# Residual chain of a gated scan layer and index-selected layers

A Trainium2 kernel in raw Bass, and a series of changes to it. Each change is traced through the code, then its result is given.

The kernel runs blocks of 512 tokens through a gated recurrent layer, and a second phase then applies layers whose weights are chosen by loaded indices. PE turns x tiles and weights against `ident` into PSUM; ACT copies out a high float32r part, DVE subtracts it for the low part, and each product is three matmuls. DVE runs the scans, Pool carries scan states and computes the normalisation scale, and SP issues most of the loads and stores. SP, PE, ACT and DVE each have a prologue for the first blocks and a `Fori` loop from block 2 to the last but one. All buffers are allocated once and reused by hand, so counted semaphores per tile or chunk are what orders the engines.

## The inputs

The reference program's inputs, by name, type and shape:

~~~text
x: float32 [2, 2048, 512]
condB_tauraws: float32 [2]
cond_256: float32 [2, 128]
condB_bn2: float32 [2]
cond_1024: float32 [2, 512]
itok_B_0_30: int32 [2]
itok_B_0_8: int32 [2]
itok_B_0_7: int32 [2]
L0_cond_tau_ctx: float32 []
L0_cond_Wg: float32 [512, 1024]
L0_cond_bg: float32 [512]
L0_cond_Wn1: float32 [128, 512]
L0_cond_bn1: float32 [128]
L0_cond_Wsoma: float32 [512, 512]
L0_cond_bsoma: float32 [512]
L0_cond_Wtemp: float32 [512, 512]
L0_cond_btemp: float32 [512]
L0_cond_Wout: float32 [512, 512]
L0_cond_gamma: float32 [512]
L0_cond_beta: float32 [512]
L1_cond_W: float32 [32, 512, 512]
L1_cond_b: float32 [32, 512]
L2_cond_W1: float32 [10, 512, 128]
L2_cond_b1: float32 [10, 128]
L2_cond_W2: float32 [10, 128, 512]
L2_cond_b2: float32 [10, 512]
L2_cond_gamma: float32 [10, 512]
L2_cond_beta: float32 [10, 512]
L3_cond_weight: float32 [8, 512, 512]
L3_cond_bias: float32 [8, 512]
~~~

## The kernel

This version passes the check below. Parts that the changes do not touch are left out, as marked.

~~~python
from contextlib import ExitStack
import concourse.bass as bass
from concourse import mybir
P = 128
BLK = 512
ALU = mybir.AluOpType
ACT = mybir.ActivationFunctionType
F32 = mybir.dt.float32
F32R = mybir.dt.float32r
I32 = mybir.dt.int32
EPS = 1e-5
def after(engine, semaphore, count):
    if not isinstance(count, int) or count > 0:
        engine.wait_ge(semaphore, count)
def residual_chain_kernel(nc: bass.Bass, t: dict, out: bass.AP):
    B, SEQ, E = t["x"].shape
    NC = E // P
    NBLK = B * SEQ // BLK
    PER_SEQ = SEQ // BLK
    TILES = BLK // P
    D = t["condB_tauraws"].shape[0]
    H = t["L0_cond_Wn1"].shape[0]
    A = t["L2_cond_W1"].shape[2]
    LAST = NBLK - 1
# ... lines 25 to 27 left out
    n_scratch = nc.dram_tensor("n_scratch", (NBLK, P, TILES, E), F32, kind="Internal").ap()
    xt_scratch = nc.dram_tensor("xt_scratch", (NBLK, P, NC, BLK), F32, kind="Internal").ap()
    mod_rows = nc.dram_tensor("mod_scratch", (D, BLK), F32, kind="Internal").ap()
    with ExitStack() as ctx:
        def sb(name, shape, dt=F32):
            return ctx.enter_context(nc.sbuf_tensor(name, shape, dt))
        def sem(name):
            return ctx.enter_context(nc.semaphore(name))
# ... lines 36 to 79 left out
        pt = [ctx.enter_context(nc.psum_tensor(f"pt{i}", [P, 512], F32)) for i in range(2)]
        pc = [ctx.enter_context(nc.psum_tensor(f"pc{i}", [P, 512], F32)) for i in range(2)]
        pm = [ctx.enter_context(nc.psum_tensor(f"pm{i}", [P, 512], F32)) for i in range(4)]
# ... lines 83 to 88 left out
        xt_out, n_out = sem("xt_out"), sem("n_out")
        small_in, wide_in = sem("small_in"), sem("wide_in")
        weight_in = [sem(f"weight_in{n}") for n in range(6)]
        idx_in = sem("idx_in")
        l1_in = [[sem(f"l1_in{b}{half}") for half in range(2)] for b in range(B)]
        l2_in, l3_in = ([sem(f"{n}{b}") for b in range(B)] for n in ("l2_in", "l3_in"))
        lw_in, b3_in = sem("lw_in"), sem("b3_in")
        yn_in, yx_in = sem("yn_in"), sem("yx_in")
        out_done = [sem(f"out_done{s}") for s in range(2)]
        setup_done, setup_v = sem("setup_done"), sem("setup_v")
        consts_v, consts_a = sem("consts_v"), sem("consts_a")
        w_turned, w_hi, w_lo = sem("w_turned"), sem("w_hi"), sem("w_lo")
        tx_done, h1_mm, u_mm, v_mm, mod_mm, soma_mm, wt_mm, wo_mm = (
            sem(n) for n in ("tx_done", "h1_mm", "u_mm", "v_mm", "mod_mm", "soma_mm", "wt_mm", "wo_mm"))
        xcopy, h1_gelu, h1_hi, soma_g, mod_raw, mod_t, z_t, temp_hi, gate_t, s_hi, ln_out = (
            sem(n) for n in ("xcopy", "h1_gelu", "h1_hi", "soma_g", "mod_raw", "mod_t", "z_t", "temp_hi",
                             "gate_t", "s_hi", "ln_out"))
        xlo, ctx_scan, z_sum, h1_lo, s_prod, s_lo, gated, prods, traces, blended, temp_lo, ln_stats, ln_mv = (
            sem(n) for n in ("xlo", "ctx_scan", "z_sum", "h1_lo", "s_prod", "s_lo", "gated", "prods", "traces",
# ... lines 108 to 146 left out
        def block_of(scratch, i):
            return scratch[bass.ds(i, 1)].rearrange("a p k e -> (a p) k e")
# ... lines 149 to 151 left out
            ("wg_x", t["L0_cond_Wg"][:, 0:E].rearrange("(n p) c -> p n c", p=P), stage_b),
            ("wsoma", t["L0_cond_Wsoma"].rearrange("(n p) c -> p n c", p=P), soma),
            ("wtemp", t["L0_cond_Wtemp"].rearrange("(n p) c -> p n c", p=P), stage_a),
            ("wout", t["L0_cond_Wout"].rearrange("(n p) c -> p n c", p=P), stage_a),
        ]
        WN1, WGC, WGX, WSOMA, WTEMP, WOUT = range(6)
        W_COUNT = [1, 4, 4, 4, 4, 4]
        W_SCALE = [1.0, 1.0, 1.0, 1.0, 1.0, 0.5]
        W_BEFORE = [sum(W_COUNT[:n]) for n in range(6)]
        BEHIND_U = [[(WGX, [0])], [(WGX, [1])], [(WGX, [2])], [(WGX, [3])]]
        BEHIND_V = [[(WSOMA, [0, 1])], [(WSOMA, [2, 3])], [(WTEMP, [0, 1])], [(WTEMP, [2, 3])]]
        def w_dest(n, k):
            if n == WN1:
                return (w[:, :, :].rearrange("p a b -> p (a b)") for w in (wn1_h, wn1_l))
            h, lo, at = [None, (wg_h, wg_l, NC), (wg_h, wg_l, 0), (ws_h, ws_l, 0), (wt_h, wt_l, 0),
                         (wo_h, wo_l, 0)][n]
            return h[:, at + k, :], lo[:, at + k, :]
        def last_block(j):
            return isinstance(j, int) and j == LAST
# ... lines 171 to 181 left out
        def _(sp):
            def load_weight(n):
                _, src, raw = L0W[n]
                if n == WTEMP:
                    sp.wait_ge(w_turned, W_BEFORE[WGC] + 4)
                if n == WOUT:
                    sp.wait_ge(w_turned, W_BEFORE[WTEMP] + 4)
                sp.dma_start(raw[:, :, :], src).then_inc(weight_in[n], 16)
            def load_x(i, j):
                if isinstance(i, int) and i == 0:
                    loaded = x_in[j] if j < 2 else first_in[j - 2]
                    sp.dma_start(x_first(j), tile_of(x_tiles, 0, j)).then_inc(loaded, 16)
                    return
                sp.wait_ge(tx_done, i * TILES + (j - 1))
                sp.dma_start(x_tok[:, j % 2, :], tile_of(x_tiles, i, j)).then_inc(x_in[j % 2], 16)
            def spread_mod(i):
                sp.wait_ge(mod_t, i + 1)
                sp.dma_start(mod_rows, h1[0:D, :]).then_inc(mod_out, 16)
                sp.wait_ge(mod_out, i * 16 + 16)
                sp.dma_start(mod[:, :, :], mod_rows.partition_broadcast(P)).then_inc(mod_in, 16)
            def store_xt(i):
                sp.wait_ge(xcopy, i * TILES + TILES)
                sp.dma_start(block_of(xt_scratch, i), x_t[:, :, :]).then_inc(xt_out, 16)
            def store_n(j):
                sp.wait_ge(ln_out, j * TILES + TILES)
                sp.dma_start(block_of(n_scratch, j), stage_a[:, :, :]).then_inc(n_out, 16)
            for j in range(TILES):
                load_x(0, j)
            load_weight(WN1)
            load_weight(WGC)
            with nc.allow_non_contiguous_dma(reason="bias columns, a few hundred words"):
                sp.dma_start(col_bn1[:, :], t["L0_cond_bn1"].rearrange("(p k) -> p k", k=1)).then_inc(small_in, 16)
                for n, src in (("bsoma", "L0_cond_bsoma"), ("bg", "L0_cond_bg"), ("btemp", "L0_cond_btemp"),
                               ("gamma", "L0_cond_gamma"), ("beta", "L0_cond_beta")):
                    sp.dma_start(cols[n][:, :], t[src].rearrange("(k p) -> p k", p=P)).then_inc(small_in, 16)
                for d in range(D):
                    sp.dma_start(blend[:, d, :], t["cond_1024"][d, :].rearrange("(k p) -> p k", p=P)).then_inc(small_in, 16)
            load_weight(WGX)
            load_weight(WSOMA)
            load_x(1, 0)
            load_x(1, 1)
            load_weight(WTEMP)
            store_xt(0)
            spread_mod(0)
            load_weight(WOUT)
            load_x(1, 2)
            load_x(1, 3)
            def step(i):
                load_x(i + 1, 0)
                load_x(i + 1, 1)
                store_xt(i)
                spread_mod(i)
                store_n(i - 1)
                load_x(i + 1, 2)
                load_x(i + 1, 3)
            step(1)
            with sp.Fori(2, LAST) as i:
                step(i)
            sp.wait_ge(idx_in, 48)
            which = [sp.value_load(idx[0:1, n:n + 1], min_val=0, max_val=m)
                     for n, m in enumerate([31, 31, 9, 9, 7, 7])]
            def cat(b):
                return which[b]
            def lang(b):
                return which[2 + b]
# ... lines 247 to 269 left out
            def load_xt_half(i, half):
                part = slice(2 * half, 2 * half + 2)
                sp.dma_start(ctx_t[:, part, :], block_of(xt_scratch, i)[:, part, :]).then_inc(yx_in, 16)
# ... lines 273 to 284 left out
            with nc.allow_non_contiguous_dma(reason="bias columns, a few hundred words"):
                for b in range(B):
                    sp.dma_start(seq["b1"][:, b, :], cols_of(t["L1_cond_b"], cat(b))).then_inc(lw_in, 16)
                    sp.dma_start(seq["lb1"][:, b, 0:1], cols_of(t["L2_cond_b1"], lang(b))).then_inc(lw_in, 16)
                    for n, src in (("b2", "L2_cond_b2"), ("gamma2", "L2_cond_gamma"), ("beta2", "L2_cond_beta")):
                        sp.dma_start(seq[n][:, b, :], cols_of(t[src], lang(b))).then_inc(lw_in, 16)
            sp.wait_ge(tx_done, NBLK * TILES)
            sp.wait_ge(n_out, 16)
            load_n_half(0, x_tok[:, :, :], 0)
            sp.wait_ge(s_hi, LAST * NC)
            sp.wait_ge(s_lo, LAST * NC)
            load_n_half(0, gate[:, :, :], 1)
            spread_mod(LAST)
            sp.wait_ge(xt_out, NBLK * 16)
            sp.wait_ge(prods, (LAST * NC + 2) * D)
            load_xt_half(0, 0)
            load_l1_half(0, 0)
            sp.wait_ge(prods, (LAST * NC + 4) * D)
            load_xt_half(0, 1)
            load_l1_half(0, 1)
            load_l2(0)
            store_n(LAST - 1)
            sp.wait_ge(temp_hi, NBLK * NC)
            sp.wait_ge(temp_lo, NBLK * NC)
            load_l3(0)
            sp.wait_ge(y_lo, NC)
            load_xt_half(1, 0)
            load_xt_half(1, 1)
            sp.wait_ge(s_prod, NBLK * NC)
            load_n_half(1, soma[:, 0:2, :], 0)
            load_n_half(1, soma[:, 2:4, :], 1)
# ... lines 316 to 330 left out
            def store_block(j):
                for k in range(TILES):
                    store_out(j, k)
            sp.wait_ge(wo_mm, NBLK * TILES)
            load_y(2)
            second_l3()
            store_block(0)
            second_l2()
            with sp.Fori(2, LAST) as i:
                load_y(i + 1)
                store_block(i - 1)
            store_block(LAST - 1)
            store_block(LAST)
            for s in range(2):
                sp.wait_ge(out_done[s], 16 * 2 * NBLK)
        @block.gpsimd
        def _(pool):
            nc.gpsimd.memset(ident[:, :], 0.0).then_inc(pool_step, 1)
            pool.wait_ge(pool_step, 1)
            nc.gpsimd.affine_select(out=ident[:, :], in_=ident[:, :], compare_op=ALU.not_equal, fill=1.0,
                                    base=0, pattern=[[-1, P]], channel_multiplier=1).then_inc(setup_done, 1)
            with nc.allow_non_contiguous_dma(reason="bias columns, a few hundred words"):
                pool.dma_start(col_wn2[:, :], t["cond_256"].rearrange("d p -> p d")).then_inc(wide_in, 16)
                pool.dma_start(col_bn2[0:D, :], t["condB_bn2"].rearrange("(d k) -> d k", k=1)).then_inc(wide_in, 16)
                pool.dma_start(taus[:, 0:1], t["L0_cond_tau_ctx"].partition_broadcast(P)).then_inc(wide_in, 16)
                pool.dma_start(taus[:, 1:1 + D], t["condB_tauraws"].partition_broadcast(P)).then_inc(wide_in, 16)
            for n, src in enumerate(("itok_B_0_30", "itok_B_0_8", "itok_B_0_7")):
                pool.dma_start(idx[0:1, 2 * n:2 * n + 2], t[src].rearrange("(a k) -> a k", a=1)).then_inc(idx_in, 16)
            eps, minus_half, minus_three, half = (const[:, q, :] for q in range(4))
            for c, value in ((eps, EPS), (minus_half, -0.5), (minus_three, -3.0), (half, 0.5)):
                nc.gpsimd.memset(c, value).then_inc(pool_step, 1)
            pool.wait_ge(pool_step, 5)
            def norm_scale(at, j, have_mv, done):
                v, y, q = newton[:, 0, :], newton[:, 1, :], newton[:, 2, :]
                pool.wait_ge(have_mv, j * TILES + TILES)
                nc.gpsimd.tensor_tensor(v, mv[:, :, 1], eps, ALU.add).then_inc(pool_step, 1)
                nc.gpsimd.tensor_tensor(nbias[:, :], mv[:, :, 0], half, ALU.mult).then_inc(pool_step, 1)
                pool.wait_ge(pool_step, at + 1)
                nc.gpsimd.tensor_tensor(y, v, minus_half, ALU.pow).then_inc(pool_step, 1)
                pool.wait_ge(pool_step, at + 3)
                nc.gpsimd.tensor_tensor(q, y, y, ALU.mult).then_inc(pool_step, 1)
                pool.wait_ge(pool_step, at + 4)
                nc.gpsimd.tensor_tensor(q, q, v, ALU.mult).then_inc(pool_step, 1)
                pool.wait_ge(pool_step, at + 5)
                nc.gpsimd.tensor_tensor(q, q, minus_three, ALU.add).then_inc(pool_step, 1)
                pool.wait_ge(pool_step, at + 6)
                nc.gpsimd.tensor_tensor(q, q, y, ALU.mult).then_inc(pool_step, 1)
                pool.wait_ge(pool_step, at + 7)
                nc.gpsimd.tensor_tensor(rstd[:, :], q, minus_half, ALU.mult).then_inc(pool_step, 1)
                nc.gpsimd.tensor_tensor(nbias[:, :], q, nbias[:, :], ALU.mult).then_inc(done, 1)
                pool.wait_ge(pool_step, at + 8)
                pool.wait_ge(done, j + 1)
            def norm1_scale(j):
                norm_scale(j * 8 + 5, j, ln_mv, ln_rstd)
            def norm2_scale(j):
                norm_scale(j * 8 + (5 + NBLK * 8), j, ln2_mv, ln2_rstd)
            def carry_context(i, k):
                pool.wait_ge(ctx_scan, i * NC + NC)
                nc.gpsimd.tensor_tensor(carry[:, 0, :], ctx_t[:, :, BLK - 1],
                                        keep[:, k:k + 1].to_broadcast([P, NC]),
                                        ALU.mult).then_inc(ctx_carry, 1)
            def carry_traces(i, m, k):
                pool.wait_ge(traces, i * (D * NC) + (m + 1) * D)
                nc.gpsimd.tensor_tensor(carry[:, 1:1 + D, m], stage_b[:, m % 2::2, BLK - 1],
                                        keep[:, k:k + 1].to_broadcast([P, D]),
                                        ALU.mult).then_inc(tr_carry, 1)
            def step(i, first=False, ends=False):
                k = 0 if ends else 1
                carry_context(i, k)
                for m in range(NC - 1):
                    carry_traces(i, m, k)
                if not first:
                    norm1_scale(i - 1)
                carry_traces(i, NC - 1, k)
# ... lines 405 to 446 left out
        def _(pe):
            def product(acc, pairs, start=True, stop=True):
                n = len(pairs)
                for q, (ah, al, bh, bl) in enumerate(pairs):
                    nc.tensor.matmul(acc, ah, bh, start=start and q == 0, stop=False)
                    nc.tensor.matmul(acc, ah, bl, start=False, stop=False)
                    last = nc.tensor.matmul(acc, al, bh, start=False, stop=stop and q == n - 1)
                return last
            def turn(acc, sources, stop=True):
                for q, src in enumerate(sources):
                    last = nc.tensor.matmul(acc[:, q * P:(q + 1) * P], src, ident[:, :], is_transpose=True,
                                            start=(q == 0), stop=stop and (q == 3), skip_group_check=True)
                return last
            def out_cols(m):
                return slice(m * P, (m + 1) * P)
            def prepare(n, chunks):
                pe.wait_ge(weight_in[n], 16)
                raw = L0W[n][2]
                for k in chunks:
                    c = W_BEFORE[n] + k
                    if c >= 4:
                        pe.wait_ge(w_hi, c - 3)
                        pe.wait_ge(w_lo, c - 3)
                    pieces = ([raw[:, 0, out_cols(q)] for q in range(4)] if n == WN1 else
                              [raw[:, q, out_cols(k)] for q in range(4)])
                    turn(pm[c % 4], pieces).then_inc(w_turned, 1)
            def prepare_behind(lists, m):
                for n, chunks in lists[m]:
                    prepare(n, chunks)
            def ready(n):
                pe.wait_ge(w_hi, W_BEFORE[n] + W_COUNT[n])
                pe.wait_ge(w_lo, W_BEFORE[n] + W_COUNT[n])
            def turn_x(i, k):
                if isinstance(i, int) and i == 0:
                    pe.wait_ge(x_in[k] if k < 2 else first_in[k - 2], 16)
                else:
                    pe.wait_ge(x_in[k % 2], (i * 2 + k // 2) * 16)
                if k == 0:
                    after(pe, mod_raw, i)
                if k == 1:
                    after(pe, soma_g, i * NC - 2)
                if k >= 2:
                    pe.wait_ge(xcopy, i * TILES + (k - 1))
                src = x_first(k) if isinstance(i, int) and i == 0 else x_tok[:, k % 2, :]
                turn(pt[k % 2], [src[:, out_cols(c)] for c in range(NC)]).then_inc(tx_done, 1)
            def of_x(wh, wl, at, o):
                return [(wh[:, at + c, o], wl[:, at + c, o], x_h[:, c, :], x_l[:, c, :]) for c in range(NC)]
            def h1_product(i):
                pe.wait_ge(xcopy, i * TILES + TILES)
                pe.wait_ge(xlo, i * TILES + TILES)
                product(pt[0][:, :], of_x(wn1_h, wn1_l, 0, slice(0, H))).then_inc(h1_mm, 1)
            def u_chunk(i, m):
                if m == 1:
                    after(pe, soma_g, i * NC - 1)
                if m == 2:
                    after(pe, soma_g, i * NC)
                if m == 3:
                    pe.wait_ge(ctx_scan, i * NC + 1)
                product(u_bank[m][:, :], of_x(wg_h, wg_l, NC, out_cols(m))).then_inc(u_mm, 1)
            def mod_product(i):
                pe.wait_ge(h1_hi, i + 1)
                pe.wait_ge(h1_lo, i + 1)
                product(pt[0][0:D, :], [(wn2_h[:, :], wn2_l[:, :], h_h[:, :], h_l[:, :])]).then_inc(mod_mm, 1)
            def v_chunk(i, m):
                if m < 3:
                    pe.wait_ge(ctx_scan, i * NC + (m + 2))
                else:
                    pe.wait_ge(z_sum, i * NC + 1)
                product(v_bank[m][:, :], of_x(wg_h, wg_l, 0, out_cols(m))).then_inc(v_mm, 1)
            def soma_chunk(i, m):
                if m < 3:
                    pe.wait_ge(z_sum, i * NC + (m + 2))
                else:
                    pe.wait_ge(soma_g, i * NC + 1)
                product(s_bank[m][:, :], of_x(ws_h, ws_l, 0, out_cols(m))).then_inc(soma_mm, 1)
            def temp_product(j, chunks):
                for c in chunks:
                    pe.wait_ge(temp_hi, j * NC + (c + 1))
                    pe.wait_ge(temp_lo, j * NC + (c + 1))
                    for m in range(NC):
                        if c == 0:
                            after(pe, ln_out, j * TILES + (m - 3))
                        o = out_cols(m)
                        nc.tensor.matmul(pm[m][:, :], wt_h[:, c, o], t_h[:, c, :], start=(c == 0), stop=False)
                        nc.tensor.matmul(pm[m][:, :], wt_h[:, c, o], t_l[:, c, :], start=False, stop=False)
                        last = nc.tensor.matmul(pm[m][:, :], wt_l[:, c, o], t_h[:, c, :], start=False,
                                                stop=(c == NC - 1))
                        if c == NC - 1:
                            last.then_inc(wt_mm, 1)
            def out_product(j, k):
                if k == 0:
                    pe.wait_ge(gate_t, j * NC + NC)
                    pe.wait_ge(s_hi, j * NC + NC)
                    pe.wait_ge(s_lo, j * NC + NC)
                tok = out_cols(k)
                product(pm[k][:, :], [(s_h[:, c, tok], s_l[:, c, tok], wo_h[:, c, :], wo_l[:, c, :])
                                      for c in range(NC)]).then_inc(wo_mm, 1)
            def step_end(i):
                for m in range(NC):
                    v_chunk(i, m)
                for k in range(TILES):
                    out_product(i - 1, k)
                for m in range(NC):
                    soma_chunk(i, m)
            def step(i):
                temp_product(i - 1, (0, 1))
                turn_x(i, 2)
                turn_x(i, 3)
                temp_product(i - 1, (2, 3))
                h1_product(i)
                u_chunk(i, 0)
                u_chunk(i, 1)
                mod_product(i)
                u_chunk(i, 2)
                u_chunk(i, 3)
                step_end(i)
            def next_x(i):
                turn_x(i + 1, 0)
                turn_x(i + 1, 1)
            pe.wait_ge(setup_done, 1)
            for k in range(TILES):
                turn_x(0, k)
            prepare(WN1, [0])
            ready(WN1)
            h1_product(0)
            prepare(WGC, range(NC))
            ready(WGC)
            for m in range(NC):
                u_chunk(0, m)
                prepare_behind(BEHIND_U, m)
                if m == 1:
                    pe.wait_ge(consts_v, 2)
                    mod_product(0)
            ready(WGX)
            for m in range(NC):
                v_chunk(0, m)
                prepare_behind(BEHIND_V, m)
            ready(WSOMA)
            for m in range(NC):
                soma_chunk(0, m)
            next_x(0)
            prepare(WOUT, range(NC))
            ready(WOUT)
            temp_product(0, (0, 1))
            turn_x(1, 2)
            turn_x(1, 3)
            h1_product(1)
            u_chunk(1, 0)
            u_chunk(1, 1)
            mod_product(1)
            temp_product(0, (2, 3))
            u_chunk(1, 2)
            u_chunk(1, 3)
            step_end(1)
            next_x(1)
            with pe.Fori(2, LAST) as i:
                step(i)
                next_x(i)
            step(LAST)
            def turn_l3(b, k, bank):
                pe.wait_ge(l3_eye, (b + 1) * NC)
                if k >= 2:
                    pe.wait_ge(l3_hi, b * NC + k - 1)
                    pe.wait_ge(l3_lo, b * NC + k - 1)
                turn(bank, [l3_raw[:, q, out_cols(k)] for q in range(4)]).then_inc(l3_turned, 1)
            def turn_y(i, c, shared=False):
                if c == 0:
                    pe.wait_ge(yn_in, i * 32 + 32)
# ... lines 615 to 618 left out
                turn(pt[c % 2], [n_tile(i, k)[:, out_cols(c)] for k in range(TILES)]).then_inc(ty_done, 1)
            def l1_product(i, b, m, between=None):
                if m == 0:
                    pe.wait_ge(y_hi, i * NC + NC)
# ... lines 623 to 631 left out
                if between:
                    between()
                product(pc[m % 2][:, :], pairs[2:], start=False).then_inc(l1_mm, 1)
            def w1_product(i, b):
                if isinstance(i, int):
# ... lines 637 to 644 left out
                pe.wait_ge(x2_lo, i * NC + NC)
                product(pc[0][:, :], pairs[3:], start=False).then_inc(w1_mm, 1)
            def xx_product(i, b, k):
                if k == 0:
# ... lines 649 to 777 left out
        def _(act):
            def prepare(n, chunks):
                for k in chunks:
                    c = W_BEFORE[n] + k
                    hi, _ = w_dest(n, k)
                    act.wait_ge(w_turned, c + 1)
                    nc.scalar.activation(hi, pm[c % 4][:, :], ACT.Identity, scale=W_SCALE[n]).then_inc(w_hi, 1)
            def prepare_behind(lists, m):
                for n, chunks in lists[m]:
                    prepare(n, chunks)
            def copy_x(i, k):
                tok = slice(k * P, (k + 1) * P)
                act.wait_ge(tx_done, i * TILES + (k + 1))
                if k == 0:
                    after(act, soma_mm, i * NC)
                    after(act, gated, i * NC)
                    after(act, xt_out, i * 16)
                src = pt[k % 2][:, :].rearrange("p (c q) -> p c q", c=NC)
                nc.scalar.activation(x_h[:, :, tok], src, ACT.Identity)
                nc.scalar.activation(x_t[:, :, tok], src, ACT.Identity).then_inc(xcopy, 1)
            def hidden(i):
                act.wait_ge(h1_mm, i + 1)
                after(act, h1_lo, i)
                after(act, mod_out, i * 16)
                nc.scalar.activation(h1[:, :], pt[0][:, :], ACT.Gelu, bias=col_bn1[:, 0:1]).then_inc(h1_gelu, 1)
                act.wait_ge(h1_gelu, i + 1)
                after(act, mod_mm, i)
                nc.scalar.activation(h_h[:, :], h1[:, :], ACT.Identity).then_inc(h1_hi, 1)
# ... lines 806 to 814 left out
            def gates(j, between=None):
                gate_tanh(j, 0)
                gate_tanh(j, 1)
                gated_soma_hi(j, 0)
                gate_tanh(j, 2)
                gated_soma_hi(j, 1)
                gate_tanh(j, 3)
                if between:
                    between()
                gated_soma_hi(j, 2)
                gated_soma_hi(j, 3)
            def soma_gelu(i, m):
                act.wait_ge(soma_mm, i * NC + (m + 1))
                after(act, s_prod, i * NC + (m - 3))
                nc.scalar.activation(soma[:, m, :], s_bank[m][:, :], ACT.Gelu,
                                     bias=cols["bsoma"][:, m:m + 1]).then_inc(soma_g, 1)
            def mod_tanh(i):
                act.wait_ge(mod_mm, i + 1)
                nc.scalar.activation(h1[0:D, :], pt[0][0:D, :], ACT.Tanh, bias=col_bn2[0:D, 0:1],
                                     scale=0.5).then_inc(mod_raw, 1)
                act.wait_ge(mod_raw, i + 1)
                nc.scalar.activation(h1[0:D, :], h1[0:D, :], ACT.Identity, bias=col_two[0:D, 0:1]).then_inc(mod_t, 1)
            def z_tanh(i, m):
                act.wait_ge(z_sum, i * NC + (m + 1))
                nc.scalar.activation(ctx_t[:, m, :], ctx_t[:, m, :], ACT.Tanh, bias=cols["bg"][:, m:m + 1],
                                     scale=0.5).then_inc(z_t, 1)
            def temporal_hi(i, m):
                after(act, wt_mm, i * NC)
                act.wait_ge(blended, i * NC + (m + 1))
                nc.scalar.activation(t_h[:, m, :], tr0[:, m % 2, :], ACT.Identity).then_inc(temp_hi, 1)
            def normalise1(j, k):
# ... lines 846 to 848 left out
                nc.scalar.activation(stage_a[:, k, :], pm[k][:, :], ACT.Identity, bias=nbias[:, k:k + 1],
                                     scale=rstd[:, k:k + 1]).then_inc(ln_out, 1)
            def traces_part(i, last=False):
                z_tanh(i, 0)
                z_tanh(i, 1)
                z_tanh(i, 2)
                temporal_hi(i, 0)
                z_tanh(i, 3)
                temporal_hi(i, 1)
                soma_gelu(i, 0)
                soma_gelu(i, 1)
                temporal_hi(i, 2)
                normalise1(i - 1, 0)
                normalise1(i - 1, 1)
                soma_gelu(i, 2)
                normalise1(i - 1, 2)
                normalise1(i - 1, 3)
                soma_gelu(i, 3)
                if not last:
                    copy_x(i + 1, 0)
                temporal_hi(i, 3)
                if not last:
                    copy_x(i + 1, 1)
            def step(i, last=False):
                copy_x(i, 2)
                copy_x(i, 3)
                gates(i - 1, lambda: hidden(i))
                mod_tanh(i)
                traces_part(i, last)
            for k in range(TILES):
                copy_x(0, k)
            prepare(WN1, [0])
            prepare(WGC, range(NC))
            act.wait_ge(consts_v, 1)
            nc.scalar.activation(alpha[:, :], taus[:, :], ACT.Tanh, scale=-0.5).then_inc(consts_a, 1)
            nc.scalar.activation(w_blend[:, :, :], dblend[:, :, :], ACT.Tanh, scale=0.5).then_inc(consts_a, 1)
            hidden(0)
            prepare_behind(BEHIND_U, 0)
            prepare_behind(BEHIND_U, 1)
            mod_tanh(0)
            prepare_behind(BEHIND_U, 2)
            prepare_behind(BEHIND_U, 3)
            for m in range(NC):
                z_tanh(0, m)
                prepare_behind(BEHIND_V, m)
            soma_gelu(0, 0)
            soma_gelu(0, 1)
            temporal_hi(0, 0)
            soma_gelu(0, 2)
            soma_gelu(0, 3)
            copy_x(1, 0)
            temporal_hi(0, 1)
            prepare(WOUT, [0, 1])
            copy_x(1, 1)
            prepare(WOUT, [2, 3])
            copy_x(1, 2)
            copy_x(1, 3)
            hidden(1)
            temporal_hi(0, 2)
            mod_tanh(1)
            temporal_hi(0, 3)
            gates(0)
            traces_part(1)
            with act.Fori(2, LAST) as i:
                step(i)
            step(LAST, last=True)
            def linear_hi(b, chunks):
                for k in chunks:
                    act.wait_ge(l1_eye, b * NC + k + 1)
                    nc.scalar.activation(l1_w(b)[0][:, k, :], l1_raw[b][:, k, :], ACT.Identity).then_inc(l1_hi, 1)
            def adapter_hi(b):
# ... lines 920 to 944 left out
            def x3_hi_part(j, m):
                after(act, l3_mm, j * TILES)
                act.wait_ge(x3_sum, j * NC + (m + 1))
                nc.scalar.activation(t_h[:, m, :], gate[:, m % 2, :], ACT.Identity).then_inc(x3_hi, 1)
            def relu_part(i, b):
                act.wait_ge(w1_mm, i + 1)
# ... lines 951 to 955 left out
            def normalise(i, k):
                act.wait_ge(ln2_rstd, i + 1)
                after(act, tn_done, i * NC)
                nc.scalar.activation(stage_a[:, k, :], pm[k][:, :], ACT.Identity, bias=nbias[:, k:k + 1],
                                     scale=rstd[:, k:k + 1]).then_inc(n2_act, 1)
            def step2(i, b, nxt, weights=False, adapter=False):
                x2_parts(i, b, 0)
                if adapter:
# ... lines 964 to 1030 left out
        def _(dve):
            def f32(ap):
                return ap.bitcast(F32)
            def prepare(n, chunks):
                for k in chunks:
                    c = W_BEFORE[n] + k
                    hi, lo = w_dest(n, k)
                    dve.wait_ge(w_hi, c + 1)
                    nc.vector.scalar_tensor_tensor(lo, pm[c % 4][:, :], W_SCALE[n], f32(hi), ALU.mult,
                                                   ALU.subtract).then_inc(w_lo, 1)
            def prepare_behind(lists, m):
                for n, chunks in lists[m]:
                    prepare(n, chunks)
            def x_lo_part(i, k):
                tok = slice(k * P, (k + 1) * P)
                dve.wait_ge(xcopy, i * TILES + (k + 1))
                nc.vector.tensor_tensor(x_l[:, :, tok], x_t[:, :, tok], f32(x_h[:, :, tok]),
                                        ALU.subtract).then_inc(xlo, 1)
            def scan_context(i, c):
                dve.wait_ge(u_mm, i * NC + (c + 1))
                if c == 0:
                    after(dve, ctx_carry, i)
                nc.vector.tensor_tensor_scan(ctx_t[:, c, :], alpha[:, 0:1].to_broadcast([P, BLK]), u_bank[c][:, :],
                                             carry[:, 0, c:c + 1], ALU.mult, ALU.add).then_inc(ctx_scan, 1)
            def hidden_lo(i):
                dve.wait_ge(h1_hi, i + 1)
                after(dve, mod_mm, i)
                nc.vector.tensor_tensor(h_l[:, :], h1[:, :], f32(h_h[:, :]), ALU.subtract).then_inc(h1_lo, 1)
# ... lines 1059 to 1068 left out
            def gates(j, between=None):
                gate_soma(j, 0)
                gate_soma(j, 1)
                gated_soma_lo(j, 0)
                gate_soma(j, 2)
                gated_soma_lo(j, 1)
                gate_soma(j, 3)
                if between:
                    between()
                gated_soma_lo(j, 2)
                gated_soma_lo(j, 3)
# ... lines 1080 to 1089 left out
            def modulate(i, m):
                dve.wait_ge(gated, i * NC + (m + 1))
                dve.wait_ge(mod_in, i * 16 + 16)
                after(dve, tr_carry, i * NC + (m - 1))
                after(dve, temp_lo, i * NC + (m - 1))
                for d, tr in enumerate((tr0, tr1)):
                    nc.vector.scalar_tensor_tensor(tr[:, m % 2, :], mod[:, d, :], w_blend[:, d, m:m + 1],
                                                   ctx_t[:, m, :], ALU.mult, ALU.mult).then_inc(prods, 1)
            def scan_traces(i, m):
                for d, tr in enumerate((tr0, tr1)):
                    dve.wait_ge(prods, i * (D * NC) + (m * D + d + 1))
                    nc.vector.tensor_tensor_scan(tr[:, m % 2, :], alpha[:, 1 + d:2 + d].to_broadcast([P, BLK]),
                                                 tr[:, m % 2, :], carry[:, D - d, m:m + 1], ALU.mult,
                                                 ALU.add).then_inc(traces, 1)
            def blend_traces(i, m):
                dve.wait_ge(traces, i * (D * NC) + (m + 1) * D)
                dve.wait_ge(tr_carry, i * NC + (m + 1))
                nc.vector.tensor_tensor(tr0[:, m % 2, :], tr0[:, m % 2, :], tr1[:, m % 2, :],
                                        ALU.add).then_inc(blended, 1)
            def temporal_lo(i, m):
                after(dve, wt_mm, i * NC)
                dve.wait_ge(temp_hi, i * NC + (m + 1))
                nc.vector.tensor_tensor(t_l[:, m, :], tr0[:, m % 2, :], f32(t_h[:, m, :]),
                                        ALU.subtract).then_inc(temp_lo, 1)
            def norm_stats(j, k):
# ... lines 1115 to 1118 left out
                nc.vector.bn_aggr(mv[:, k, :], stats[:, k, :]).then_inc(ln_mv, 1)
            def traces_part(i, last=False):
                gate_sum(i, 0)
                gate_x(i, 0)
                modulate(i, 0)
                gate_sum(i, 1)
                scan_traces(i, 0)
                gate_sum(i, 2)
                gate_x(i, 1)
                modulate(i, 1)
                blend_traces(i, 0)
                gate_sum(i, 3)
                scan_traces(i, 1)
                temporal_lo(i, 0)
                norm_stats(i - 1, 0)
                gate_x(i, 2)
                modulate(i, 2)
                blend_traces(i, 1)
                norm_stats(i - 1, 1)
                scan_traces(i, 2)
                norm_stats(i - 1, 2)
                norm_stats(i - 1, 3)
                temporal_lo(i, 1)
                gate_x(i, 3)
                modulate(i, 3)
                blend_traces(i, 2)
                scan_traces(i, 3)
                temporal_lo(i, 2)
                blend_traces(i, 3)
                if not last:
                    x_lo_part(i + 1, 0)
                temporal_lo(i, 3)
                if not last:
                    x_lo_part(i + 1, 1)
            def step(i, last=False):
                x_lo_part(i, 2)
                x_lo_part(i, 3)
                gates(i - 1, lambda: hidden_lo(i))
                for c in range(NC):
                    scan_context(i, c)
                traces_part(i, last)
            nc.vector.memset(keep[:, :], 1.0).then_inc(setup_v, 1)
            nc.vector.memset(carry[:, :, :], 0.0).then_inc(setup_v, 1)
            nc.vector.memset(col_two[:, :], 2.0).then_inc(setup_v, 1)
            dve.wait_ge(setup_v, 3)
            nc.vector.memset(keep[:, 0:1], 0.0).then_inc(setup_v, 1)
            for k in range(TILES):
                x_lo_part(0, k)
            prepare(WN1, [0])
            prepare(WGC, range(NC))
            dve.wait_ge(small_in, 16 * 8)
            dve.wait_ge(wide_in, 16 * 4)
            for d in range(D):
                nc.vector.tensor_tensor(dblend[:, d, :], blend[:, d, :], blend[:, 1 - d, :],
                                        ALU.subtract).then_inc(setup_v, 1)
            nc.vector.tensor_scalar(cols["bg"][:, :], cols["bg"][:, :], 0.5, None, ALU.mult).then_inc(setup_v, 1)
            nc.vector.tensor_scalar(cols["btemp"][:, :], cols["btemp"][:, :], 0.5, None, ALU.mult).then_inc(setup_v, 1)
            nc.vector.tensor_scalar(col_bn2[0:D, :], col_bn2[0:D, :], 0.5, None, ALU.mult).then_inc(consts_v, 1)
            dve.wait_ge(consts_a, 2)
            nc.vector.tensor_scalar(alpha[:, :], alpha[:, :], 0.5, 0.5, ALU.mult, ALU.add).then_inc(setup_v, 1)
            nc.vector.tensor_scalar(w_blend[:, :, :], w_blend[:, :, :], 0.125, 0.125, ALU.mult,
                                    ALU.add).then_inc(setup_v, 1)
            dve.wait_ge(setup_v, 8 + D)
            nc.vector.tensor_scalar(wn2_h[:, :], col_wn2[:, :], 1.0, None, ALU.mult).then_inc(setup_v, 1)
            dve.wait_ge(setup_v, 9 + D)
            nc.vector.tensor_tensor(wn2_l[:, :], col_wn2[:, :], f32(wn2_h[:, :]), ALU.subtract).then_inc(consts_v, 1)
# ... lines 1185 to 1197 left out
            gate_sum(0, 3)
            gate_x(0, 2)
            scan_traces(0, 0)
            prepare_behind(BEHIND_V, 3)
            gate_x(0, 3)
            modulate(0, 1)
            blend_traces(0, 0)
            scan_traces(0, 1)
            temporal_lo(0, 0)
            modulate(0, 2)
            blend_traces(0, 1)
            x_lo_part(1, 0)
            prepare(WOUT, [0, 1])
            x_lo_part(1, 1)
            prepare(WOUT, [2, 3])
            temporal_lo(0, 1)
            scan_traces(0, 2)
            modulate(0, 3)
            x_lo_part(1, 2)
            x_lo_part(1, 3)
            blend_traces(0, 2)
            scan_traces(0, 3)
            hidden_lo(1)
            temporal_lo(0, 2)
            blend_traces(0, 3)
            scan_context(1, 0)
            temporal_lo(0, 3)
            scan_context(1, 1)
            gates(0)
            scan_context(1, 2)
            scan_context(1, 3)
            traces_part(1)
            with dve.Fori(2, LAST) as i:
                step(i)
            step(LAST, last=True)
            def biases():
                dve.wait_ge(lw_in, 16 * 5 * B)
                nc.vector.tensor_tensor(seq["b1b2"][:, :, :], seq["b1"][:, :, :], seq["b2"][:, :, :], ALU.add)
                nc.vector.tensor_tensor(seq["beta_b2"][:, :, :], seq["beta2"][:, :, :], seq["b2"][:, :, :],
                                        ALU.subtract).then_inc(bias_done, 1)
            def subject_lo(b, k, bank):
# ... lines 1239 to 1257 left out
            def x3_sum_part(j, b, m):
# ... lines 1259 to 1263 left out
                nc.vector.scalar_tensor_tensor(gate[:, m % 2, :], n2_bank(j, m)[:, :], seq["gamma2"][:, b, m:m + 1],
                                               soma[:, m, :], ALU.mult, ALU.add).then_inc(x3_sum, 1)
            def x3_lo_part(j, m):
                after(dve, l3_mm, j * TILES)
# ... lines 1268 to 1390 left out
_INS = ['x', 'condB_tauraws', 'cond_256', 'condB_bn2', 'cond_1024', 'itok_B_0_30', 'itok_B_0_8', 'itok_B_0_7',
# ... lines 1392 to 1395 left out
def kernel(**inputs):
# ... lines 1397 to 1402 left out
    for name in _INS:
# ... lines 1404 to 1407 left out
        args[name] = nc.dram_tensor(f"in_{name}_dram", a.shape, _mybir.dt.from_np(a.dtype), kind="ExternalInput").ap()
    x = arrays["in_x_dram"]
    out = nc.dram_tensor("out_0_dram", x.shape, _mybir.dt.from_np(x.dtype), kind="ExternalOutput").ap()
# ... lines 1411 to 1414 left out
~~~

## The check

Each version is built for the chip and then run in the instruction-level simulator with its race detector on. The run must end, and the outputs must be finite and agree with the reference within bounds. A version can fail by a data race (a PSUM bank conflict among them), a semaphore race, a deadlock, NaN or inf, wrong values, a read of memory that it has not written, or a refusal by the build. The simulator fills memory that was never written with NaN and refuses most reads of bytes that still belong to an earlier tile.

## Change 1, to the kernel above

This one passes the check and is taken as given; a later change starts from it.

~~~diff
--- before.py
+++ after.py
@@ -491,10 +491,14 @@
                 turn(pt[k % 2], [src[:, out_cols(c)] for c in range(NC)]).then_inc(tx_done, 1)
             def of_x(wh, wl, at, o):
                 return [(wh[:, at + c, o], wl[:, at + c, o], x_h[:, c, :], x_l[:, c, :]) for c in range(NC)]
-            def h1_product(i):
+            def h1_product(i, between=None):
                 pe.wait_ge(xcopy, i * TILES + TILES)
                 pe.wait_ge(xlo, i * TILES + TILES)
-                product(pt[0][:, :], of_x(wn1_h, wn1_l, 0, slice(0, H))).then_inc(h1_mm, 1)
+                pairs = of_x(wn1_h, wn1_l, 0, slice(0, H))
+                product(pt[0][:, :], pairs[:2], stop=False)
+                if between:
+                    between()
+                product(pt[0][:, :], pairs[2:], start=False).then_inc(h1_mm, 1)
             def u_chunk(i, m):
                 if m == 1:
                     after(pe, soma_g, i * NC - 1)
@@ -541,9 +545,11 @@
                 tok = out_cols(k)
                 product(pm[k][:, :], [(s_h[:, c, tok], s_l[:, c, tok], wo_h[:, c, :], wo_l[:, c, :])
                                       for c in range(NC)]).then_inc(wo_mm, 1)
-            def step_end(i):
+            def step_end(i, first=False):
                 for m in range(NC):
                     v_chunk(i, m)
+                if first:
+                    ready(WOUT)
                 for k in range(TILES):
                     out_product(i - 1, k)
                 for m in range(NC):
~~~

## Change 2, on top of change 1

This one passes the check and is taken as given; later changes start from it.

~~~diff
--- before.py
+++ after.py
@@ -158,7 +158,7 @@
         W_COUNT = [1, 4, 4, 4, 4, 4]
         W_SCALE = [1.0, 1.0, 1.0, 1.0, 1.0, 0.5]
         W_BEFORE = [sum(W_COUNT[:n]) for n in range(6)]
-        BEHIND_U = [[(WGX, [0])], [(WGX, [1])], [(WGX, [2])], [(WGX, [3])]]
+        BEHIND_U = [[(WGX, [0])], [(WGX, [1, 2])], [(WGX, [3])], []]
         BEHIND_V = [[(WSOMA, [0, 1])], [(WSOMA, [2, 3])], [(WTEMP, [0, 1])], [(WTEMP, [2, 3])]]
         def w_dest(n, k):
             if n == WN1:
@@ -231,9 +231,9 @@
                 load_x(i + 1, 1)
                 store_xt(i)
                 spread_mod(i)
-                store_n(i - 1)
                 load_x(i + 1, 2)
                 load_x(i + 1, 3)
+                store_n(i - 1)
             step(1)
             with sp.Fori(2, LAST) as i:
                 step(i)
@@ -574,8 +574,7 @@
                 turn_x(0, k)
             prepare(WN1, [0])
             ready(WN1)
-            h1_product(0)
-            prepare(WGC, range(NC))
+            h1_product(0, lambda: prepare(WGC, range(NC)))
             ready(WGC)
             for m in range(NC):
                 u_chunk(0, m)
@@ -591,19 +590,21 @@
             for m in range(NC):
                 soma_chunk(0, m)
             next_x(0)
-            prepare(WOUT, range(NC))
-            ready(WOUT)
-            temp_product(0, (0, 1))
+            ready(WTEMP)
+            temp_product(0, (0,))
             turn_x(1, 2)
             turn_x(1, 3)
+            temp_product(0, (1,))
             h1_product(1)
             u_chunk(1, 0)
             u_chunk(1, 1)
+            temp_product(0, (2, 3))
             mod_product(1)
-            temp_product(0, (2, 3))
             u_chunk(1, 2)
             u_chunk(1, 3)
-            step_end(1)
+            pe.wait_ge(gate_t, NC)
+            prepare(WOUT, range(NC))
+            step_end(1, first=True)
             next_x(1)
             with pe.Fori(2, LAST) as i:
                 step(i)
@@ -890,10 +891,9 @@
             nc.scalar.activation(w_blend[:, :, :], dblend[:, :, :], ACT.Tanh, scale=0.5).then_inc(consts_a, 1)
             hidden(0)
             prepare_behind(BEHIND_U, 0)
+            mod_tanh(0)
             prepare_behind(BEHIND_U, 1)
-            mod_tanh(0)
             prepare_behind(BEHIND_U, 2)
-            prepare_behind(BEHIND_U, 3)
             for m in range(NC):
                 z_tanh(0, m)
                 prepare_behind(BEHIND_V, m)
@@ -904,16 +904,14 @@
             soma_gelu(0, 3)
             copy_x(1, 0)
             temporal_hi(0, 1)
-            prepare(WOUT, [0, 1])
             copy_x(1, 1)
-            prepare(WOUT, [2, 3])
             copy_x(1, 2)
             copy_x(1, 3)
             hidden(1)
             temporal_hi(0, 2)
-            mod_tanh(1)
             temporal_hi(0, 3)
-            gates(0)
+            gates(0, lambda: mod_tanh(1))
+            prepare(WOUT, range(NC))
             traces_part(1)
             with act.Fori(2, LAST) as i:
                 step(i)
@@ -1213,25 +1211,24 @@
             modulate(0, 2)
             blend_traces(0, 1)
             x_lo_part(1, 0)
-            prepare(WOUT, [0, 1])
+            temporal_lo(0, 1)
             x_lo_part(1, 1)
-            prepare(WOUT, [2, 3])
-            temporal_lo(0, 1)
-            scan_traces(0, 2)
             modulate(0, 3)
             x_lo_part(1, 2)
             x_lo_part(1, 3)
+            scan_traces(0, 2)
             blend_traces(0, 2)
             scan_traces(0, 3)
-            hidden_lo(1)
             temporal_lo(0, 2)
             blend_traces(0, 3)
+            hidden_lo(1)
+            temporal_lo(0, 3)
             scan_context(1, 0)
-            temporal_lo(0, 3)
             scan_context(1, 1)
             gates(0)
             scan_context(1, 2)
             scan_context(1, 3)
+            prepare(WOUT, range(NC))
             traces_part(1)
             with dve.Fori(2, LAST) as i:
                 step(i)
~~~

## Change 3, on top of change 2

~~~diff
--- before.py
+++ after.py
@@ -205,9 +205,11 @@
             def store_n(j):
                 sp.wait_ge(ln_out, j * TILES + TILES)
                 sp.dma_start(block_of(n_scratch, j), stage_a[:, :, :]).then_inc(n_out, 16)
-            for j in range(TILES):
-                load_x(0, j)
+            load_x(0, 0)
+            load_x(0, 1)
             load_weight(WN1)
+            load_x(0, 2)
+            load_x(0, 3)
             load_weight(WGC)
             with nc.allow_non_contiguous_dma(reason="bias columns, a few hundred words"):
                 sp.dma_start(col_bn1[:, :], t["L0_cond_bn1"].rearrange("(p k) -> p k", k=1)).then_inc(small_in, 16)
@@ -570,9 +572,11 @@
                 turn_x(i + 1, 0)
                 turn_x(i + 1, 1)
             pe.wait_ge(setup_done, 1)
-            for k in range(TILES):
-                turn_x(0, k)
+            turn_x(0, 0)
+            turn_x(0, 1)
             prepare(WN1, [0])
+            turn_x(0, 2)
+            turn_x(0, 3)
             ready(WN1)
             h1_product(0, lambda: prepare(WGC, range(NC)))
             ready(WGC)
@@ -882,9 +886,11 @@
                 gates(i - 1, lambda: hidden(i))
                 mod_tanh(i)
                 traces_part(i, last)
-            for k in range(TILES):
-                copy_x(0, k)
+            copy_x(0, 0)
+            copy_x(0, 1)
             prepare(WN1, [0])
+            copy_x(0, 2)
+            copy_x(0, 3)
             prepare(WGC, range(NC))
             act.wait_ge(consts_v, 1)
             nc.scalar.activation(alpha[:, :], taus[:, :], ACT.Tanh, scale=-0.5).then_inc(consts_a, 1)
@@ -1166,9 +1172,11 @@
             nc.vector.memset(col_two[:, :], 2.0).then_inc(setup_v, 1)
             dve.wait_ge(setup_v, 3)
             nc.vector.memset(keep[:, 0:1], 0.0).then_inc(setup_v, 1)
-            for k in range(TILES):
-                x_lo_part(0, k)
+            x_lo_part(0, 0)
+            x_lo_part(0, 1)
             prepare(WN1, [0])
+            x_lo_part(0, 2)
+            x_lo_part(0, 3)
             prepare(WGC, range(NC))
             dve.wait_ge(small_in, 16 * 8)
             dve.wait_ge(wide_in, 16 * 4)
~~~

The change moves the load, transpose and splitting of `WN1` between the second and third x tiles of the first block, on four engines. Two things are to be checked: whether the waits on `tx_done`, `xcopy`, `w_turned`, `w_hi` and `w_lo` can all be met in the new order, and whether the buffers of `WN1` and of `x_first(2)` and `x_first(3)` stay disjoint while both are in use.

PE's `prepare(WN1, [0])` has c = 0, so it skips the `w_hi` and `w_lo` waits and needs only `weight_in[0]`, whose load SP issues without a wait. `w_turned` 1 releases ACT's copy behind `copy_x(0, 1)`, and `w_hi` 1 releases DVE's part behind `x_lo_part(0, 1)`. `turn_x(0, 2)` and `turn_x(0, 3)` wait for `xcopy` 1 and 2, raised by copies ahead of `WN1` on ACT. `copy_x(0, 2)` then takes `tx_done` 3, and `x_lo_part(0, 2)` takes `xcopy` 3. Every stream holds `WN1` at the same point, so no engine awaits work behind its own wait.

SP issues the four x loads and the `WN1` load without a wait among them in the version it starts from too, so those buffers are already filled side by side, each under its own semaphore. `WN1` is turned into `pm[0]`, the x tiles into `pt[0]` and `pt[1]`. Its parts go to `wn1_h` and `wn1_l`, the x parts to `x_h`, `x_t` and `x_l`. The next chunk in `pm[0]`, c = 4, waits for `w_hi` and `w_lo` 1.

Verdict: it passes the check.

Result: the version passed the check.

## Change 4, on top of change 2

~~~diff
--- before.py
+++ after.py
@@ -231,9 +231,9 @@
                 load_x(i + 1, 1)
                 store_xt(i)
                 spread_mod(i)
+                store_n(i - 1)
                 load_x(i + 1, 2)
                 load_x(i + 1, 3)
-                store_n(i - 1)
             step(1)
             with sp.Fori(2, LAST) as i:
                 step(i)
@@ -570,9 +570,11 @@
                 turn_x(i + 1, 0)
                 turn_x(i + 1, 1)
             pe.wait_ge(setup_done, 1)
-            for k in range(TILES):
-                turn_x(0, k)
+            turn_x(0, 0)
+            turn_x(0, 1)
             prepare(WN1, [0])
+            turn_x(0, 2)
+            turn_x(0, 3)
             ready(WN1)
             h1_product(0, lambda: prepare(WGC, range(NC)))
             ready(WGC)
@@ -882,9 +884,11 @@
                 gates(i - 1, lambda: hidden(i))
                 mod_tanh(i)
                 traces_part(i, last)
-            for k in range(TILES):
-                copy_x(0, k)
+            copy_x(0, 0)
+            copy_x(0, 1)
             prepare(WN1, [0])
+            copy_x(0, 2)
+            copy_x(0, 3)
             prepare(WGC, range(NC))
             act.wait_ge(consts_v, 1)
             nc.scalar.activation(alpha[:, :], taus[:, :], ACT.Tanh, scale=-0.5).then_inc(consts_a, 1)
@@ -1166,9 +1170,11 @@
             nc.vector.memset(col_two[:, :], 2.0).then_inc(setup_v, 1)
             dve.wait_ge(setup_v, 3)
             nc.vector.memset(keep[:, 0:1], 0.0).then_inc(setup_v, 1)
-            for k in range(TILES):
-                x_lo_part(0, k)
+            x_lo_part(0, 0)
+            x_lo_part(0, 1)
             prepare(WN1, [0])
+            x_lo_part(0, 2)
+            x_lo_part(0, 3)
             prepare(WGC, range(NC))
             dve.wait_ge(small_in, 16 * 8)
             dve.wait_ge(wide_in, 16 * 4)
~~~

The change puts `store_n(i - 1)` back before the last two x loads of a step, and moves `WN1` between the first block's x tiles on three engines. Two things are to be checked: whether the `ln_out` count that `store_n` awaits is reachable before those loads are issued, and whether the waits on `w_turned`, `xcopy` and `w_hi` are met with `WN1` in its new position.

`store_n(i - 1)` waits for `ln_out` 4i, raised by `normalise1(i - 1, 0)` to `normalise1(i - 1, 3)` in ACT's `traces_part(i)`. Those read the `pm` banks that `out_product(i - 1, k)` fills in PE's `step_end(i)`, so everything ahead of them belongs to block i or earlier. The tiles of block i were loaded in SP's preceding step, or in its prologue for block 1, and `spread_mod(i)`, which `modulate` awaits, stands before the store. The first user of the held loads is `turn_x(i + 1, 2)`, in PE's next step. SP's wait thus holds back nothing that leads to its own count.

SP issues all four x loads and then `WN1` without a wait. PE turns tiles 0 and 1, then `WN1` on `weight_in[0]` alone, as c = 0 skips the other waits. ACT takes `tx_done` 1 and 2, `w_turned` 1, then `tx_done` 3 and 4. DVE takes `xcopy` 1 and 2, `w_hi` 1, then `xcopy` 3 and 4. `turn_x(0, 2)` and `turn_x(0, 3)` need `xcopy` 1 and 2, raised ahead of ACT's `WN1`. `ready(WN1)` finds `w_hi` and `w_lo` at 1, and `h1_product(0, ...)` finds `xcopy` and `xlo` at 4.

Verdict: it passes the check.

Result: the version passed the check.

## Change 5, on top of change 2

~~~diff
--- before.py
+++ after.py
@@ -205,10 +205,12 @@
             def store_n(j):
                 sp.wait_ge(ln_out, j * TILES + TILES)
                 sp.dma_start(block_of(n_scratch, j), stage_a[:, :, :]).then_inc(n_out, 16)
-            for j in range(TILES):
-                load_x(0, j)
+            for k in range(TILES):
+                load_x(0, k)
             load_weight(WN1)
             load_weight(WGC)
+            load_weight(WGX)
+            load_weight(WSOMA)
             with nc.allow_non_contiguous_dma(reason="bias columns, a few hundred words"):
                 sp.dma_start(col_bn1[:, :], t["L0_cond_bn1"].rearrange("(p k) -> p k", k=1)).then_inc(small_in, 16)
                 for n, src in (("bsoma", "L0_cond_bsoma"), ("bg", "L0_cond_bg"), ("btemp", "L0_cond_btemp"),
@@ -216,8 +218,6 @@
                     sp.dma_start(cols[n][:, :], t[src].rearrange("(k p) -> p k", p=P)).then_inc(small_in, 16)
                 for d in range(D):
                     sp.dma_start(blend[:, d, :], t["cond_1024"][d, :].rearrange("(k p) -> p k", p=P)).then_inc(small_in, 16)
-            load_weight(WGX)
-            load_weight(WSOMA)
             load_x(1, 0)
             load_x(1, 1)
             load_weight(WTEMP)
@@ -904,7 +904,9 @@
             soma_gelu(0, 3)
             copy_x(1, 0)
             temporal_hi(0, 1)
+            prepare(WOUT, [0, 1])
             copy_x(1, 1)
+            prepare(WOUT, [2, 3])
             copy_x(1, 2)
             copy_x(1, 3)
             hidden(1)
~~~

The change issues the `WGX` and `WSOMA` loads before the bias columns and adds two partial calls of `prepare(WOUT, ...)` to the Activation prologue. Two things are to be checked: whether the `w_turned` counts awaited by the added calls can be reached before `gates(0)` raises `gate_t`, and whether `w_hi` rises once per weight chunk, as `ready` and the Vector engine's `prepare` assume.

The five weights before `WOUT` have 1 + 4 + 4 + 4 + 4 chunks, so `w_turned` stands at 17 when they are done. ACT's added `prepare(WOUT, [0, 1])` starts with c = 17 and waits for `w_turned` 18. PE raises that count in its own `prepare(WOUT, range(NC))`, which stands behind `turn_x(1, 3)`, `h1_product(1)` and `pe.wait_ge(gate_t, NC)`.

PE passes `temp_product(0, (0,))` and `turn_x(1, 2)`, since `copy_x(1, 0)` has raised `xcopy` to 5. `turn_x(1, 3)` waits for `xcopy` 6, which `copy_x(1, 1)` raises, and that copy stands in ACT's stream behind the added call. ACT waits for PE's eighteenth weight turn, PE for ACT's sixth x copy, and neither can advance. `gates(0, ...)`, the source of `gate_t`, lies further behind on ACT.

`w_hi` would rise eight times for the four `WOUT` chunks, as the later `prepare(WOUT, range(NC))` remains, while `ready(WOUT)` counts to 21. ACT never passes the first added call, so this second fault is not reached. The moved loads of `WGX` and `WSOMA` have no waits and play no part. The kernel hangs.

Verdict: it deadlocks.

Result: the version deadlocked.

~~~text
DeadlockException: Deadlock detected!
simulate(): machine quiescent with 26 timeline(s) still parked — deadlock:
  core 0 I-1168: parked on DeviceAcquire { device: Engine { engine: PE, component: WAIT_STAGE }, role: OTHER, parts: DeviceParts { mask: 65535, mode: 0 } }
  core 0 I-1168: parked on SemWait { wait: SyncWait { sync_type: semaphore, id: 146, ant_name: Some("xcopy"), wait_mode: sem_ge_imm, wait_value: Some(6), wait_reg: None }, receive_overhead_ns: 29 }
  core 0 I-1169: parked on DeviceAcquire { device: Engine { engine: PE, component: WAIT_STAGE }, role: OTHER, parts: DeviceParts { mask: 65535, mode: 0 } }
  core 0 I-1170: parked on DeviceAcquire { device: Engine { engine: PE, component: WAIT_STAGE }, role: OTHER, parts: DeviceParts { mask: 65535, mode: 0 } }
[cut]
~~~
